# A change to a kernel

A Trainium2 kernel in raw Bass. Each change is traced through the code before it is run; then its result is given, and at the end why.

## The inputs

The reference program's inputs, by name, type and shape:

~~~text
x: float32 [8, 64, 64, 96]
L0_conv_in_proj_w: float32 [384, 96]
L0_conv_conv_w: float32 [192, 1, 3, 3]
L0_conv_conv_b: float32 [192]
L0_conv_x_proj_w: float32 [4, 38, 192]
L0_conv_dt_projs_w: float32 [4, 192, 6]
L0_conv_dt_projs_b: float32 [4, 192]
L0_conv_A_logs: float32 [768, 16]
L0_conv_Ds: float32 [768]
L0_conv_out_norm_w: float32 [192]
L0_conv_out_norm_b: float32 [192]
L0_conv_out_proj_w: float32 [96, 192]
L1_attn_Wqkv: float32 [96, 288]
L1_attn_bqkv: float32 [288]
L1_attn_Wff: float32 [96, 96]
L1_attn_bff: float32 [96]
L1_ffn_W1: float32 [384, 96]
L1_ffn_b1: float32 [384]
L1_ffn_W2: float32 [96, 384]
L1_ffn_b2: float32 [96]
~~~

## The kernel

This version passes the check below. Parts that the changes do not touch are left out, as marked.

~~~python
import concourse.bass as bass
from concourse import mybir
from contextlib import ExitStack
FP32 = mybir.dt.float32
BF16 = mybir.dt.bfloat16
FP16 = mybir.dt.float16
FP8 = mybir.dt.float8e5
ALU = mybir.AluOpType
ACT = mybir.ActivationFunctionType
ds = bass.ds
H = W = 64
L = H * W
C = 96
DI = 192
NSTATE = 16
RANK = 6
NK = 4
HEADS = 6
TILES = 3
SEG = 1024
NSEG = L // SEG
CH = 512
NCH = L // CH
SPLIT = 3
FF = 4 * C
PAD = H + 2
def at(ap, i):
    if isinstance(i, int):
        return ap[:, i]
    rest = "".join(f" d{n}" for n in range(len(ap.shape) - 2))
    if not rest:
        return ap[:, ds(i, 1)]
    names = rest.split()
    return ap[:, ds(i, 1)].rearrange(f"p o{rest} -> p (o {names[0]})" + "".join(" " + n for n in names[1:]))
def memory(nc, ctx):
    def sb(name, shape, dt=FP32):
        return ctx.enter_context(nc.sbuf_tensor(name, shape, dt))
    def ps(name, shape, dt=FP32):
        return ctx.enter_context(nc.psum_tensor(name, shape, dt))
    def sem(name):
        return ctx.enter_context(nc.semaphore(name))
    return sb, ps, sem
def phase1(nc, a, scan_in, gn, NP):
    ctx = ExitStack()
    with ctx:
# ... lines 46 to 87 left out
        NJ = TILES * NCH
        CHAIN = 5
        block = ctx.enter_context(nc.Block())
        @block.sync
        def _(sp):
            for dst, src in ((w_in[:, :, :], a["w_in_x"]), (gmat[:, :], a["gmat"]), (ident[:, :], a["ident"]),
                             (taps[:, :, :], a["taps"]), (cbias[:, :], a["conv_b"])):
                sp.dma_start(dst, src).then_inc(w_loaded, 16)
            sp.sem_inc(stored0, 32)
            sp.sem_inc(stored, 48)
            with sp.Fori(0, NP) as p:
                sp.wait_ge(proj_mm, p * NJ + 1)
                for i in range(2):
                    sp.dma_start(xin[:, i, :], a["xT"][:, ds((p * 2 + i) * L, L)]).then_inc(x_loaded, 16)
                for t in range(TILES):
                    q = p * TILES + t
                    sp.wait_ge(stored0, q * 16 + 32)
                    sp.wait_ge(silu_done, q * NCH + NCH + 4)
                    sp.wait_ge(flip_dve, q * 2 + 2)
                    sp.sem_inc(sp_tick, 1)
                    sp.wait_ge(flip_pool, q + 1)
                    for k in range(NK):
                        src = at(order[0][:, :, :], q % 2) if k == 0 else order[k][:, :]
                        dst = scan_in[ds((p * NK + k) * NSEG, NSEG), :, t, :].rearrange("s p j -> p s j")
                        sp.dma_start(dst, src.rearrange("p (s j) -> p s j", s=NSEG)).then_inc(stored0 if k == 0 else stored, 16)
            sp.wait_ge(pad_zeroed, 2)
            for s in range(2):
                for t in range(TILES):
                    sp.dma_start(scan_in[NP * NK * NSEG + s, :, t, :], zeros[:, :]).then_inc(zero_stored, 16)
            sp.wait_ge(zero_stored, 16 * 2 * TILES)
            sp.wait_ge(stored0, 16 * NP * TILES + 32)
            sp.wait_ge(stored, 48 * (NP * TILES + 1))
        @block.gpsimd
        def _(pool):
            nc.gpsimd.memset(padded[:, :, :, :], 0.0).then_inc(pad_zeroed, 1)
            nc.gpsimd.memset(zeros[:, :], 0.0).then_inc(pad_zeroed, 1)
            with pool.Fori(0, NP * TILES) as q:
                pool.wait_ge(silu_done, q * NCH + NCH + 4)
                pool.wait_ge(stored, q * 48 + 48)
                pool.sem_inc(pool_tick, 1)
                nc.gpsimd.tensor_copy(order[2][:, ::-1], at(order[0][:, :, :], q % 2)).then_inc(flip_pool, 1)
        @block.vector
        def _(dve):
            nc.vector.memset(eps[:, :], 1e-5).then_inc(diag_made, 1)
            dve.wait_ge(w_loaded, 80)
            for c in range(2):
                for tap in range(9):
                    nc.vector.tensor_scalar(diag[:, c, tap, :], ident[:, :], taps[:, c, tap:tap + 1], None,
                                            ALU.mult).then_inc(diag_made, 1)
            dve.sem_inc(proj_mm, 1)
            with dve.Fori(0, NP) as p:
                dve.wait_ge(x_loaded, p * 32 + 32)
                for i in range(2):
                    for c in range(NCH):
                        last = nc.vector.bn_stats(bst[:, i, c, :], xin[:, i, c * CH:(c + 1) * CH])
                last.then_inc(small, 1)
                dve.wait_ge(small, p * CHAIN + 1)
                dve.sem_inc(dve_tick, 1)
                for i in range(2):
                    last = nc.vector.bn_aggr(mv[:, i, :], bst[:, i, :, :].rearrange("p c s -> p (c s)"))
                last.then_inc(small, 1)
                dve.wait_ge(stat_mm, p * 2 + 1)
                nc.vector.tensor_copy(gmean[:, :], pstat[:, 0, :]).then_inc(small, 1)
                dve.wait_ge(small, p * CHAIN + 3)
                nc.vector.tensor_tensor(dev[:, :], mv[:, :, 0], gmean[:, :], ALU.subtract).then_inc(small, 1)
                dve.wait_ge(small, p * CHAIN + 4)
                nc.vector.tensor_tensor(dev[:, :], dev[:, :], dev[:, :], ALU.mult).then_inc(gn_done, 1)
                dve.wait_ge(gn_done, p * 3 + 1)
                nc.vector.tensor_tensor(wvar[:, :], dev[:, :], mv[:, :, 1], ALU.add).then_inc(small, 1)
                dve.wait_ge(sd_done, p + 1)
                nc.vector.reciprocal(gn[:, 0, ds(p * 2, 2)], gsd[:, :]).then_inc(gn_done, 1)
                dve.wait_ge(gn_done, p * 3 + 2)
                nc.vector.scalar_tensor_tensor(gn[:, 1, ds(p * 2, 2)], gmean[:, :], -1.0, gn[:, 0, ds(p * 2, 2)],
                                               ALU.mult, ALU.mult).then_inc(gn_done, 1)
                for t in range(TILES):
                    q = p * TILES + t
                    dve.wait_ge(silu_done, q * NCH + NCH + 4)
                    dve.wait_ge(stored, q * 48 + 48)
                    x0 = at(order[0][:, :, :], q % 2).rearrange("p (h w) -> p w h", h=H)
                    nc.vector.tensor_copy(order[1][:, :].rearrange("p (w h) -> p w h", w=W), x0).then_inc(flip_dve, 1)
                    dve.wait_ge(flip_dve, q * 2 + 1)
                    nc.vector.tensor_copy(order[3][:, :], order[1][:, ::-1]).then_inc(flip_dve, 1)
        @block.scalar
        def _(act):
            act.wait_ge(pad_zeroed, 1)
            act.sem_inc(proj_out, 3)
            act.sem_inc(silu_done, 4)
            with act.Fori(0, NP) as p:
                act.wait_ge(stat_mm, p * 2 + 2)
                act.wait_ge(diag_made, 1)
                nc.scalar.activation(gsd[:, :], pstat[:, 1, :], ACT.Sqrt, bias=eps[:, :]).then_inc(sd_done, 1)
                act.wait_ge(gn_done, p * 3 + 3)
                for i in range(2):
                    nc.scalar.activation(xin[:, i, :], xin[:, i, :], ACT.Identity, bias=gn[:, 1, ds(p * 2 + i, 1)],
                                         scale=gn[:, 0, ds(p * 2 + i, 1)]).then_inc(normed, 1)
                for j in range(NJ):
                    t, c = divmod(j, NCH)
                    act.wait_ge(proj_mm, p * NJ + j + 2)
                    if c == 0:
                        act.wait_ge(conv_mm, p * NJ + NCH * (t + 1))
                    nc.scalar.activation(padded[:, t, 1 + 8 * c:9 + 8 * c, 1:W + 1],
                                         pproj[:, j % 3, :].rearrange("p (h w) -> p h w", w=W),
                                         ACT.Identity).then_inc(proj_out, 1)
                for j in range(NJ):
                    t, c = divmod(j, NCH)
                    act.wait_ge(conv_mm, p * NJ + NJ + j + 1)
                    if c == 0:
                        act.wait_ge(stored0, (p * TILES + t) * 16 + 16)
                    nc.scalar.activation(at(order[0][:, :, :], (p * TILES + t) % 2)[:, c * CH:(c + 1) * CH],
                                         pconv[:, j % 4, :], ACT.Silu,
                                         bias=cbias[:, t // 2:t // 2 + 1]).then_inc(silu_done, 1)
        @block.tensor
        def _(pe):
            pe.wait_ge(w_loaded, 80)
            pe.wait_ge(diag_made, 19)
            pe.sem_inc(conv_mm, NJ)
            with pe.Fori(0, NP) as p:
                pe.wait_ge(small, p * CHAIN + 2)
                nc.tensor.matmul(pstat[:, 0, :], gmat[:, :], mv[:, :, 0], start=True, stop=True).then_inc(stat_mm, 1)
                pe.wait_ge(small, p * CHAIN + 5)
                nc.tensor.matmul(pstat[:, 1, :], gmat[:, :], wvar[:, :], start=True, stop=True).then_inc(stat_mm, 1)
                pe.wait_ge(normed, p * 2 + 2)
                for j in range(NJ):
                    t, c = divmod(j, NCH)
                    pe.wait_ge(proj_out, p * NJ + j + 1)
                    cols = slice(c * CH, (c + 1) * CH)
                    if t < 2:
                        last = nc.tensor.matmul(pproj[:, j % 3, :], w_in[:, 0, :], xin[:, t, cols], start=True, stop=True)
                    else:
                        nc.tensor.matmul(pproj[:, j % 3, :], w_in[:, 1, :], xin[:, 0, cols], start=True, stop=False)
                        last = nc.tensor.matmul(pproj[:, j % 3, :], w_in[:, 2, :], xin[:, 1, cols], start=False, stop=True)
                    last.then_inc(proj_mm, 1)
                for j in range(NJ):
                    t, c = divmod(j, NCH)
                    if c == 0:
                        pe.wait_ge(proj_out, p * NJ + NCH * (t + 1) + 3)
                    pe.wait_ge(silu_done, p * NJ + j + 1)
                    for tap in range(9):
                        dy, dx = divmod(tap, 3)
                        last = nc.tensor.matmul(pconv[:, j % 4, :], diag[:, t // 2, tap, :],
                                                padded[:, t, 8 * c + dy:8 * c + dy + 8, dx:dx + W],
                                                start=(tap == 0), stop=(tap == 8))
                    last.then_inc(conv_mm, 1)
def phase2(nc, a, scan_in, scan_out, NP):
    NS = NP * NK * NSEG
    LEAD = 3
    RING = 4
    FIRST_USES = 2 + TILES + LEAD
    Z_AT = 2
    PROJECT_AT = (4, 6)
    DT_AT = 7
    SPLIT_AT = (11, 13, 15)
    STEP_USES = TILES * (NSTATE + 1) + len(PROJECT_AT)
    HN, HP, HY, HS = 1, 4, 4, 2
    def uses_before(s, t, n, kind, last):
        extra = sum(1 for at_ in PROJECT_AT if at_ < n) if last else 0
        return s * STEP_USES + t * (NSTATE + 1) + (FIRST_USES + n + (n > Z_AT) + extra + (kind != "C"))
    ctx = ExitStack()
    with ctx:
        sb, ps, sem = memory(nc, ctx)
        x = sb("x", [128, 2, TILES, SEG])
        dt = sb("dt", [128, 2 * TILES, SEG])
        dtx = sb("dtx", [128, 2 * TILES, SEG])
        partsB = sb("partsB", [SPLIT * 32, 2, SEG], BF16)
        partsC = sb("partsC", [SPLIT * 32, 2, SEG], BF16)
        xdbl = sb("xdbl", [96, SEG])
        hi = sb("hi", [96, SEG], BF16)
        mid = sb("mid", [96, SEG], BF16)
        lo = sb("lo", [96, SEG], BF16)
        rest = sb("rest", [96, SEG])
        tail = sb("tail", [128, SEG])
        relu = sb("relu", [128, SEG])
        dA = sb("dA", [128, RING, SEG])
        h = sb("h", [128, RING, SEG])
        Cb = sb("Cb", [128, RING, SEG])
        prod = sb("prod", [128, RING, SEG])
        ybuf = sb("ybuf", [128, SEG])
        state = sb("state", [128, TILES * NSTATE])
        sel = sb("sel", [96, TILES, NSTATE, 128], BF16)
        ident = sb("ident", [128, 128])
        wx = sb("wx", [128, TILES, 96])
        wdt = sb("wdt", [2 * RANK, 128])
        bdt = sb("bdt", [128, NK * TILES])
        Aneg = sb("Aneg", [128, NK * TILES * NSTATE])
        bc = ps("bc", [128, 2, SEG])
        shared = ps("shared", [128, SEG])
        ysum = ps("ysum", [128, SEG])
        c_loaded = sem("c_loaded")
        a_ready = sem("a_ready")
        x_loaded = sem("x_loaded")
        wx_loaded = sem("wx_loaded")
        wdt_loaded = sem("wdt_loaded")
        parts_loaded = sem("parts_loaded")
        bc_ready = sem("bc_ready")
        shared_full = sem("shared_full")
        shared_free = sem("shared_free")
        hi_done = sem("hi_done")
        split_done = sem("split_done")
        sp_self = sem("sp_self")
        sp_done = sem("sp_done")
        dt_done = sem("dt_done")
        dtx_done = sem("dtx_done")
        exp_done = sem("exp_done")
        u_done = sem("u_done")
        scan_done = sem("scan_done")
        st_done = sem("st_done")
        p_done = sem("p_done")
        y_done = sem("y_done")
        y_evac = sem("y_evac")
        y_stored = sem("y_stored")
        block = ctx.enter_context(nc.Block())
        @block.sync
        def _(sp):
            for dst, src in ((sel[:, :, :, :], a["sel"]), (ident[:, :], a["ident"]), (bdt[:, :], a["dt_b"]),
                             (Aneg[:, :], a["A_logs"])):
                sp.dma_start(dst, src).then_inc(c_loaded, 16)
            def load_x(s, slot):
                sp.dma_start(at(x[:, :, :, :], slot), scan_in[ds(s, 1), :, :, :].rearrange("o p t j -> p (o t) j")
                             ).then_inc(x_loaded, 16)
            def order_of(s):
                return (s // NSEG) % NK
            def load_wx(s):
                sp.dma_start(wx[:, :, :], a["wx"][ds(order_of(s), 1), :, :, :].rearrange("o p t m -> p (o t) m")
                             ).then_inc(wx_loaded, 16)
            def load_wdt(q):
                sp.dma_start(wdt[:, :], a["wdt"][ds(order_of(q // TILES) * TILES + q % TILES, 1), :, :]
                             .rearrange("o p m -> (o p) m")).then_inc(wdt_loaded, 16)
            def stack_parts(slot):
                for part, src in enumerate((hi, mid, lo)):
                    for dst, row in ((partsB, 32), (partsC, 64)):
                        sp.dma_start(at(dst[32 * part:32 * part + 32, :, :], slot), src[row:row + 32, :]
                                     ).then_inc(parts_loaded, 16)
            load_x(0, 0)
            load_wx(0)
            load_wdt(0)
            sp.sem_inc(y_stored, 32)
            sp.wait_ge(x_loaded, 16)
            load_x(1, 1)
            sp.wait_ge(shared_full, 1)
            load_wx(1)
            sp.wait_ge(split_done, 3)
            stack_parts(0)
            for q in range(TILES):
                sp.wait_ge(shared_full, 2 + q)
                load_wdt(q + 1)
            sp.wait_ge(parts_loaded, 96)
            sp.wait_ge(split_done, 6)
            stack_parts(1)
            with sp.Fori(0, NS) as s:
                sp.wait_ge(dtx_done, s * TILES + TILES)
                sp.wait_ge(shared_full, s * STEP_USES + FIRST_USES)
                sp.wait_ge(x_loaded, s * 16 + 32)
                load_x(s + 2, s % 2)
                load_wx(s + 2)
                with sp.Fori(0, TILES) as t:
                    q = s * TILES + t
                    sp.wait_ge(shared_full, uses_before(s, t, Z_AT, "z", False) + 1)
                    load_wdt(q + 4)
                    sp.wait_ge(y_evac, q + 2)
                    sp.dma_start(scan_out[ds(s, 1), :, ds(t, 1), :].rearrange("o p t j -> (o p) (t j)"), ybuf[:, :]
                                 ).then_inc(y_stored, 16)
                sp.wait_ge(split_done, s * 3 + 9)
                stack_parts(s % 2)
            sp.wait_ge(x_loaded, 16 * (NS + 2))
            sp.wait_ge(wx_loaded, 16 * (NS + 2))
            sp.wait_ge(wdt_loaded, 16 * (NS * TILES + 4))
            sp.wait_ge(parts_loaded, 96 * (NS + 2))
            sp.wait_ge(y_stored, 16 * (NS * TILES + 2))
        @block.tensor
        def _(pe):
            def project(slot, halves=(0, 1)):
                for half in halves:
                    cols = slice(half * CH, half * CH + CH)
                    for t in range(TILES):
                        rhs = at(x[:, :, t, :], slot)[:, cols]
                        last = nc.tensor.matmul(shared[0:96, cols], wx[:, t, :], rhs,
                                                start=(t == 0), stop=(t == TILES - 1))
                last.then_inc(shared_full, 1)
            def spread_dt():
                for half in range(2):
                    cols = slice(half * CH, half * CH + CH)
                    last = nc.tensor.matmul(shared[:, cols], wdt[:, :], xdbl[0:2 * RANK, cols], start=True, stop=True)
                last.then_inc(shared_full, 1)
            def broadcast(parts, out, q, n):
                kind, slot = q % TILES, (q // TILES) % 2
                for half in range(2):
                    cols = slice(half * CH, half * CH + CH)
                    last = nc.tensor.matmul(out[:, cols], at(sel[:, :, n, :], kind), at(parts[:, :, cols], slot),
                                            start=True, stop=True)
                return last
            pe.sem_inc(y_done, HY - 1)
            pe.wait_ge(c_loaded, 64)
            pe.wait_ge(wx_loaded, 16)
            pe.wait_ge(x_loaded, 16)
            project(0)
            for half in range(2):
                nc.tensor.matmul(ysum[:, half * CH:half * CH + CH], ident[:, :],
                                 x[:, 0, 0, half * CH:half * CH + CH], start=True, stop=False)
            for t in range(TILES):
                pe.wait_ge(wdt_loaded, 16 + 16 * t)
                pe.wait_ge(shared_free, 1 + t)
                spread_dt()
            pe.wait_ge(wx_loaded, 32)
            pe.wait_ge(x_loaded, 32)
            pe.wait_ge(shared_free, 1 + TILES)
            project(1)
            pe.wait_ge(parts_loaded, 96)
            for n in range(LEAD):
                pe.wait_ge(shared_free, 2 + TILES + n)
                broadcast(partsC, shared, 0, n).then_inc(shared_full, 1)
                if n >= 2:
                    pe.wait_ge(scan_done, n - 1 + HN)
                broadcast(partsB, bc[:, n % 2, :], 0, n).then_inc(bc_ready, 1)
            def add_product(n):
                for half in range(2):
                    cols = slice(half * CH, half * CH + CH)
                    last = nc.tensor.matmul(ysum[:, cols], ident[:, :], prod[:, n % RING, cols],
                                            start=(n == 0), stop=(n == NSTATE - 1))
                last.then_inc(y_done, 1)
            def tile(s, t, last):
                q = s * TILES + t
                for n in range(NSTATE):
                    ahead = n + LEAD
                    qa, na = (q, ahead) if ahead < NSTATE else (q + 1, ahead - NSTATE)
                    if ahead == NSTATE:
                        pe.wait_ge(parts_loaded, s * 96 + 192)
                    pe.wait_ge(shared_free, uses_before(s, t, n, "C", last))
                    broadcast(partsC, shared, qa, na).then_inc(shared_full, 1)
                    pe.wait_ge(scan_done, q * NSTATE + (n + 2 + HN))
                    broadcast(partsB, bc[:, na % 2, :], qa, na).then_inc(bc_ready, 1)
                    if n == Z_AT:
                        pe.wait_ge(wdt_loaded, q * 16 + 64)
                        pe.wait_ge(shared_free, uses_before(s, t, n, "z", last))
                        spread_dt()
                    if last and n in PROJECT_AT:
                        pe.wait_ge(wx_loaded, s * 16 + 48)
                        pe.wait_ge(x_loaded, s * 16 + 48)
                        pe.wait_ge(shared_free, uses_before(s, t, n, "projection", last))
                        project(s % 2, (PROJECT_AT.index(n),))
                    pe.wait_ge(p_done, q * NSTATE + (n + HP))
                    if n == 1:
                        pe.wait_ge(y_evac, q + 1)
                    add_product((n - 1) % NSTATE)
            with pe.Fori(0, NS) as s:
                with pe.Fori(0, TILES - 1) as t:
                    tile(s, t, False)
                tile(s, TILES - 1, True)
            pe.wait_ge(p_done, NS * TILES * NSTATE + HP)
            add_product(NSTATE - 1)
        @block.scalar
        def _(act):
            nc.scalar.preload_act_table_set("natural_log_exp_and_others")
            act.wait_ge(c_loaded, 64)
            nc.scalar.activation(Aneg[:, :], Aneg[:, :], ACT.Exp).then_inc(a_ready, 1)
            act.wait_ge(a_ready, 1)
            nc.scalar.activation(Aneg[:, :], Aneg[:, :], ACT.Copy, scale=-1.0).then_inc(a_ready, 1)
            act.wait_ge(a_ready, 2)
            act.sem_inc(st_done, HS)
            def take_projection(cols=slice(0, SEG)):
                nc.scalar.activation(xdbl[:, cols], shared[0:96, cols], ACT.Copy).then_inc(shared_free, 1)
            def take_z(q):
                col = ((q // (NSEG * TILES)) % NK) * TILES + q % TILES
                nc.scalar.activation(tail[:, :], shared[:, :], ACT.Abs, bias=bdt[:, ds(col, 1)]).then_inc(sp_self, 1)
                nc.scalar.activation(relu[:, :], shared[:, :], ACT.Relu, bias=bdt[:, ds(col, 1)]).then_inc(shared_free, 1)
            def tail_exp(q):
                act.wait_ge(sp_self, q * 2 + 1)
                nc.scalar.activation(tail[:, :], tail[:, :], ACT.Exp, scale=-1.0).then_inc(sp_self, 1)
            def tail_ln(q):
                act.wait_ge(sp_self, q * 2 + 2)
                nc.scalar.activation(tail[:, :], tail[:, :], ACT.Ln, bias=1.0).then_inc(sp_done, 1)
            def take_y(q):
                act.wait_ge(y_done, q * NSTATE + HY)
                act.wait_ge(y_stored, q * 16 + 16)
                nc.scalar.activation(ybuf[:, :], ysum[:, :], ACT.Copy).then_inc(y_evac, 1)
            def decay(q, n):
                col = ((q // (NSEG * TILES)) % NK) * (TILES * NSTATE) + (q % TILES) * NSTATE + n
                nc.scalar.activation(dA[:, n % RING, :], at(dt[:, :, :], q % (2 * TILES)),
                                     ACT.Exp, scale=Aneg[:, ds(col, 1)]).then_inc(exp_done, 1)
            def take_c(n):
                nc.scalar.activation(Cb[:, n % RING, :], shared[:, :], ACT.Copy).then_inc(shared_free, 1)
            act.wait_ge(shared_full, 1)
            take_projection()
            act.wait_ge(shared_free, 1)
            nc.scalar.activation(hi[:, :], xdbl[:, :], ACT.Copy).then_inc(hi_done, 1)
            for q in range(TILES):
                act.wait_ge(shared_full, 2 + q)
                if q:
                    act.wait_ge(dt_done, q)
                take_z(q)
                tail_exp(q)
                tail_ln(q)
            act.wait_ge(shared_full, 2 + TILES)
            act.wait_ge(split_done, 3)
            take_projection()
            act.wait_ge(shared_free, 2 + TILES)
            act.wait_ge(parts_loaded, 96)
            nc.scalar.activation(hi[:, :], xdbl[:, :], ACT.Copy).then_inc(hi_done, 1)
            act.wait_ge(dt_done, 1)
            for n in range(LEAD):
                decay(0, n)
                act.wait_ge(shared_full, 3 + TILES + n)
                take_c(n)
            def tile(s, t, last):
                q = s * TILES + t
                for n in range(NSTATE):
                    ahead = n + LEAD
                    qa, na = (q, ahead) if ahead < NSTATE else (q + 1, ahead - NSTATE)
                    if ahead == NSTATE:
                        act.wait_ge(dt_done, q + 2)
                    act.wait_ge(scan_done, q * NSTATE + (n + HN))
                    decay(qa, na)
                    if n == 1:
                        take_y(q)
                    if n - 1 == Z_AT:
                        act.wait_ge(shared_full, uses_before(s, t, n - 1, "z", last) + 1)
                        act.wait_ge(dt_done, q + TILES)
                        take_z(q + TILES)
                    if last and n - 1 in PROJECT_AT:
                        half = PROJECT_AT.index(n - 1)
                        act.wait_ge(shared_full, uses_before(s, t, n - 1, "projection", last) + 1)
                        act.wait_ge(split_done, s * 3 + 6)
                        take_projection(slice(half * CH, half * CH + CH))
                    act.wait_ge(shared_full, uses_before(s, t, n, "C", last) + 1)
                    act.wait_ge(p_done, q * NSTATE + (n + HP))
                    take_c(na)
                    if n % 2:
                        act.wait_ge(scan_done, q * NSTATE + (n + 1 + HN))
                        nc.scalar.activation(
                            state[:, ds(t * NSTATE + (n - 1), 2)],
                            h[:, (n - 1) % RING:(n - 1) % RING + 2, SEG - 1:SEG].rearrange("p n o -> p (n o)"),
                            ACT.Copy).then_inc(st_done, 1)
                    if n == Z_AT + 2:
                        tail_exp(q + TILES)
                    if n == Z_AT + 4:
                        tail_ln(q + TILES)
                    if last and n == PROJECT_AT[1] + 1:
                        act.wait_ge(shared_free, uses_before(s, t, n, "C", last))
                        act.wait_ge(parts_loaded, s * 96 + 192)
                        nc.scalar.activation(hi[:, :], xdbl[:, :], ACT.Copy).then_inc(hi_done, 1)
            with act.Fori(0, NS) as s:
                with act.Fori(0, TILES - 1) as t:
                    tile(s, t, False)
                tile(s, TILES - 1, True)
            take_y(NS * TILES)
        @block.vector
        def _(dve):
            dve.sem_inc(scan_done, HN)
            def tile(q, t, first_segment):
                dve.wait_ge(dtx_done, q + 1)
                for n in range(NSTATE):
                    dve.wait_ge(bc_ready, q * NSTATE + (n + 1))
                    nc.vector.tensor_tensor(bc[:, n % 2, :], bc[:, n % 2, :], at(dtx[:, :, :], q % (2 * TILES)),
                                            ALU.mult).then_inc(u_done, 1)
                    dve.wait_ge(exp_done, q * NSTATE + (n + 1))
                    dve.wait_ge(p_done, q * NSTATE + (n - 3 + HP))
                    dve.wait_ge(st_done, q * (NSTATE // 2) + (n // 2 - 1 + HS))
                    dve.wait_ge(u_done, q * NSTATE + (n + 1))
                    nc.vector.tensor_tensor_scan(h[:, n % RING, :], dA[:, n % RING, :], bc[:, n % 2, :],
                                                 0.0 if first_segment else state[:, ds(t * NSTATE + n, 1)],
                                                 ALU.mult, ALU.add).then_inc(scan_done, 1)
            with dve.Fori(0, NP * NK) as order:
                with dve.Fori(0, TILES) as t:
                    tile(order * (NSEG * TILES) + t, t, True)
                with dve.Fori(1, NSEG) as seg:
                    with dve.Fori(0, TILES) as t:
                        tile((order * NSEG + seg) * TILES + t, t, False)
            dve.wait_ge(p_done, NS * TILES * NSTATE + HP)
            dve.wait_ge(st_done, NS * TILES * NSTATE // 2 + HS)
            dve.sem_inc(scan_done, 1)
        @block.gpsimd
        def _(pool):
            nc.gpsimd.memset(prod[:, RING - 1, :], 0.0).then_inc(p_done, HP)
            def split(step, parts=3):
                if parts in (0, 3):
                    nc.gpsimd.tensor_tensor(mid[:, :], xdbl[:, :], hi[:, :], ALU.subtract).then_inc(split_done, 1)
                if parts in (1, 3):
                    nc.gpsimd.tensor_tensor(rest[:, :], xdbl[:, :], hi[:, :], ALU.subtract).then_inc(split_done, 1)
                if parts in (2, 3):
                    pool.wait_ge(split_done, step * 3 + 2)
                    nc.gpsimd.tensor_tensor(lo[:, :], rest[:, :], mid[:, :], ALU.subtract).then_inc(split_done, 1)
            def make_dt(q):
                nc.gpsimd.tensor_tensor(at(dt[:, :, :], q % (2 * TILES)), tail[:, :], relu[:, :], ALU.add
                                        ).then_inc(dt_done, 1)
            def make_dtx(q, xs, xt):
                pool.wait_ge(dt_done, q + 1)
                nc.gpsimd.tensor_tensor(at(dtx[:, :, :], q % (2 * TILES)), at(dt[:, :, :], q % (2 * TILES)),
                                        at(x[:, :, :, :].rearrange("p s t j -> p (s t) j"), xs * TILES + xt),
                                        ALU.mult).then_inc(dtx_done, 1)
            pool.wait_ge(hi_done, 1)
            split(0)
            for q in range(TILES):
                pool.wait_ge(sp_done, q + 1)
                make_dt(q)
                make_dtx(q, 0, q)
            pool.wait_ge(parts_loaded, 96)
            pool.wait_ge(hi_done, 2)
            split(1)
            def tile(s, t, last):
                q = s * TILES + t
                for n in range(NSTATE):
                    pool.wait_ge(exp_done, q * NSTATE + (n + 2))
                    pool.wait_ge(y_done, q * NSTATE + (n - 3 + HY))
                    pool.wait_ge(scan_done, q * NSTATE + (n + 1 + HN))
                    nc.gpsimd.tensor_tensor(prod[:, n % RING, :], h[:, n % RING, :], Cb[:, n % RING, :],
                                            ALU.mult).then_inc(p_done, 1)
                    if n == DT_AT:
                        pool.wait_ge(sp_done, q + (TILES + 1))
                        make_dt(q + TILES)
                    if n == DT_AT + 2:
                        pool.wait_ge(x_loaded, s * 16 + 32)
                        make_dtx(q + TILES, (s + 1) % 2, t)
                    if last and n in SPLIT_AT:
                        part = SPLIT_AT.index(n)
                        if part == 0:
                            pool.wait_ge(parts_loaded, s * 96 + 192)
                            pool.wait_ge(hi_done, s + 3)
                        split(s + 2, part)
            with pool.Fori(0, NS) as s:
                with pool.Fori(0, TILES - 1) as t:
                    tile(s, t, False)
                tile(s, TILES - 1, True)
def phase3(nc, a, scan_in, scan_out, x1T, gn, NP):
    ctx = ExitStack()
    with ctx:
        sb, ps, sem = memory(nc, ctx)
        y = [sb(f"p3_y{k}", [128, L]) for k in range(NK)]
        xc = sb("p3_xc", [128, L])
        acc = sb("p3_acc", [128, TILES, L])
        x = sb("p3_x", [C, 2, L])
        Ds = sb("p3_Ds", [128, TILES, NK])
        Dsum = sb("p3_Dsum", [128, TILES])
        w_z = sb("p3_w_z", [C, 3, 128])
        wo = sb("p3_wo", [128, TILES, C])
        norm = sb("p3_norm", [128, 2, TILES])
        meanw = sb("p3_meanw", [128, TILES, 2])
        spread = sb("p3_spread", [2, TILES, 128])
        eps = sb("p3_eps", [2, 1])
        mrow = sb("p3_mrow", [2, CH])
        sdrow = sb("p3_sdrow", [2, CH])
        rrow = sb("p3_rrow", [2, CH])
        d = sb("p3_d", [128, TILES, CH])
        sq = sb("p3_sq", [128, TILES, CH])
        gate = sb("p3_gate", [128, TILES, CH])
        xn = sb("p3_xn", [C, 2, CH])
        xo = sb("p3_xo", [C, 2, CH])
        pwide = ps("p3_pwide", [128, TILES, CH])
        pz = ps("p3_pz", [128, 2, CH])
        pout = ps("p3_pout", [C, 2, CH])
        prow = ps("p3_prow", [2, CH])
        w_loaded = sem("p3_w_loaded")
        y_loaded = sem("p3_y_loaded")
        x_loaded = sem("p3_x_loaded")
        setup = sem("p3_setup")
        pair_sum = sem("p3_pair_sum")
        pe_tick = sem("p3_pe_tick")
        acc_step = sem("p3_acc_step")
        x_used = sem("p3_x_used")
        row_mm = sem("p3_row_mm")
        wide_mm = sem("p3_wide_mm")
        z_mm = sem("p3_z_mm")
        out_mm = sem("p3_out_mm")
        mrow_done = sem("p3_mrow_done")
        d_done = sem("p3_d_done")
        sq_done = sem("p3_sq_done")
        sd_done = sem("p3_sd_done")
        r_done = sem("p3_r_done")
        dn_done = sem("p3_dn_done")
        aff_done = sem("p3_aff_done")
        xn_done = sem("p3_xn_done")
        silu_done = sem("p3_silu_done")
        g_done = sem("p3_g_done")
        xo_done = sem("p3_xo_done")
        stored = sem("p3_stored")
        block = ctx.enter_context(nc.Block())
        cols = lambda c: ds(c * CH, CH)
        @block.sync
        def _(sp):
            for dst, src in ((Ds[:, :, :], a["Ds"]), (w_z[:, :, :], a["w_in_z"]), (wo[:, :, :], a["wo"]),
                             (norm[:, :, :], a["norm"]), (meanw[:, :, :], a["meanw"]), (spread[:, :, :], a["spread"])):
                sp.dma_start(dst, src).then_inc(w_loaded, 16)
            sp.sem_inc(stored, 16)
            with sp.Fori(0, NP) as p:
                sp.wait_ge(xo_done, p * NCH + 1)
                for i in range(2):
                    sp.dma_start(x[:, i, :], a["xT"][:, ds((p * 2 + i) * L, L)]).then_inc(x_loaded, 16)
                for t in range(TILES):
                    sp.wait_ge(acc_step, (p * TILES + t) * 3 + 1)
                    for dst, src in ((xc, (scan_in, 0)), (y[0], (scan_out, 0)), (y[3], (scan_out, 3)),
                                     (y[1], (scan_out, 1)), (y[2], (scan_out, 2))):
                        from_ = src[0][ds((p * NK + src[1]) * NSEG, NSEG), :, t, :].rearrange("s p j -> p s j")
                        sp.dma_start(dst[:, :].rearrange("p (s j) -> p s j", s=NSEG), from_).then_inc(y_loaded, 16)
                with sp.Fori(0, NCH) as c:
                    sp.wait_ge(xo_done, p * NCH + c + 2)
                    for i in range(2):
                        sp.dma_start(x1T[:, ds((p * 2 + i) * L + c * CH, CH)], xo[:, i, :]).then_inc(stored, 16)
            sp.wait_ge(stored, 32 * NP * NCH + 16)
        @block.gpsimd
        def _(pool):
            with pool.Fori(0, NP) as p:
                with pool.Fori(0, TILES) as t:
                    q = p * TILES + t
                    pool.wait_ge(y_loaded, q * 80 + 80)
                    nc.gpsimd.tensor_tensor(y[1][:, :], y[1][:, :], y[3][:, ::-1], ALU.add).then_inc(pair_sum, 1)
                with pool.Fori(0, NCH) as c:
                    g = p * NCH + c
                    pool.wait_ge(aff_done, g * TILES + TILES)
                    pool.wait_ge(silu_done, g * TILES + TILES)
                    nc.gpsimd.tensor_tensor(gate[:, :, :], gate[:, :, :], sq[:, :, :], ALU.mult).then_inc(g_done, 1)
        @block.vector
        def _(dve):
            nc.vector.memset(eps[:, :], 1e-5).then_inc(setup, 1)
            dve.wait_ge(w_loaded, 96)
            nc.vector.tensor_reduce(Dsum[:, :], Ds[:, :, :], mybir.AxisListType.X, ALU.add).then_inc(setup, 1)
# ... lines 701 to 731 left out
        def _(act):
            act.wait_ge(setup, 1)
            with act.Fori(0, NP) as p:
                act.wait_ge(x_loaded, p * 32 + 32)
                with act.Fori(0, NCH) as c:
                    g = p * NCH + c
                    for i in range(2):
                        nc.scalar.activation(xn[:, i, :], x[:, i, cols(c)], ACT.Identity, bias=gn[:, 1, ds(p * 2 + i, 1)],
                                             scale=gn[:, 0, ds(p * 2 + i, 1)]).then_inc(xn_done, 1)
                    act.wait_ge(row_mm, g * 2 + 1)
                    nc.scalar.activation(mrow[:, :], prow[:, :], ACT.Copy).then_inc(mrow_done, 1)
                    act.wait_ge(d_done, g + 1)
                    nc.scalar.activation(sq[:, :, :], d[:, :, :], ACT.Square).then_inc(sq_done, 1)
                    act.wait_ge(row_mm, g * 2 + 2)
                    nc.scalar.activation(sdrow[:, :], prow[:, :], ACT.Sqrt, bias=eps[:, :]).then_inc(sd_done, 1)
                    for t in range(TILES):
                        act.wait_ge(z_mm, g * TILES + (t + 1))
                        nc.scalar.activation(gate[:, t, :], pz[:, t % 2, :], ACT.Silu).then_inc(silu_done, 1)
                    act.wait_ge(dn_done, g + 1)
                    for t in range(TILES):
                        nc.scalar.activation(sq[:, t, :], d[:, t, :], ACT.Identity, bias=norm[:, 1, t:t + 1],
                                             scale=norm[:, 0, t:t + 1]).then_inc(aff_done, 1)
# ... lines 754 to 788 left out
def phase4(nc, a, x1T, gram, rstd, NG):
    PERI = NCH
# ... lines 791 to 814 left out
        def _(sp):
            sp.dma_start(ident[:, :], a["ident"]).then_inc(w_loaded, 16)
            sp.sem_inc(x_loaded, 16)
            with sp.Fori(0, NG) as g:
                sp.wait_ge(tok_mm, g + 1)
                sp.wait_ge(x_loaded, g * 16 + 16)
                sp.dma_start(at(xt[:, :, :], g % 2), x1T[:, ds(g * CH, CH)]).then_inc(x_loaded, 16)
            sp.wait_ge(x_loaded, 16 * (NG + 1))
        @block.vector
        def _(dve):
            nc.vector.memset(eps[:, :], 1e-5).then_inc(setup, 1)
            nc.vector.memset(xh[:, :, :, C:C + 1], 1.0).then_inc(setup, 1)
            dve.sem_inc(xh_done, 2)
            with dve.Fori(0, NG) as g:
                dve.wait_ge(tok_mm, g + 3)
                tok = at(ptok[:, :, 0:4 * C], g % 2).rearrange("p (j c) -> p j c", j=4)
                for j in range(4):
                    last = nc.vector.bn_stats(bst[:, j, :], tok[:, j, :])
                last.then_inc(chain, 1)
                dve.wait_ge(chain, g * 3 + 1)
                dve.sem_inc(dve_tick, 1)
                for j in range(4):
                    last = nc.vector.bn_aggr(mv[:, j, :], bst[:, j, :])
                last.then_inc(chain, 1)
                dve.wait_ge(sd_done, g + 1)
                nc.vector.reciprocal(at(rstd[:, :, :], g), sd[:, :]).then_inc(chain, 1)
                dve.wait_ge(chain, g * 3 + 3)
                dve.wait_ge(gram_mm, g + 1)
                for j in range(4):
                    last = nc.vector.tensor_scalar(at(xh[:, :, j, 0:C], g % 2), tok[:, j, :], mv[:, j, 0:1],
                                                   rstd[:, ds(g, 1), j], ALU.subtract, ALU.mult)
                last.then_inc(xh_done, 1)
        @block.scalar
        def _(act):
            act.wait_ge(setup, 1)
            act.sem_inc(gram_out, 1)
            with act.Fori(0, NG // PERI) as b:
                with act.Fori(0, PERI) as c:
                    g = b * PERI + c
                    act.wait_ge(chain, g * 3 + 2)
                    nc.scalar.activation(sd[:, :], mv[:, :, 1], ACT.Sqrt, bias=eps[:, :]).then_inc(sd_done, 1)
                act.wait_ge(gram_mm, b * PERI + PERI + 2)
                nc.scalar.activation(at(gram[:, :, :], b), pgram[:, 0:C + 1], ACT.Copy).then_inc(gram_out, 1)
        @block.tensor
        def _(pe):
            pe.wait_ge(w_loaded, 16)
            pe.wait_ge(setup, 2)
            pe.sem_inc(tok_mm, 2)
            pe.sem_inc(gram_mm, 2)
            def transpose(c):
                for j in range(4):
                    last = nc.tensor.transpose(ptok[:, c % 2, j * C:(j + 1) * C], xt[:, c % 2, j::4], ident[0:C, 0:C])
                last.then_inc(tok_mm, 1)
            def add_gram(c):
                for j in range(4):
                    block_j = xh[:, c % 2, j, :]
                    last = nc.tensor.matmul(pgram[:, 0:C + 1], block_j, block_j, start=(c == 0 and j == 0),
                                            stop=(c == PERI - 1 and j == 3))
                last.then_inc(gram_mm, 1)
            with pe.Fori(0, NG // PERI) as b:
                pe.wait_ge(gram_out, b + 1)
                for c in range(PERI):
                    g = b * PERI + c
                    pe.wait_ge(x_loaded, g * 16 + 32)
                    pe.wait_ge(xh_done, g + 1)
                    transpose(c)
                    if c:
                        pe.wait_ge(xh_done, g + 2)
                        add_gram(c - 1)
                pe.wait_ge(xh_done, b * PERI + (PERI + 2))
                add_gram(PERI - 1)
# ... lines 886 to 908 left out
        def _(sp):
            for dst, src in ((ident[:, :], a["ident"]), (wq[:, :], a["wq"]), (wk[:, :], a["wk"]), (wv[:, :], a["wv"]),
                             (wff[:, :], a["wff"]), (bff[C:C + 1, :], a["bff"]), (heads[:, :], a["heads"]),
                             (center[:, :], a["center"])):
                sp.dma_start(dst, src).then_inc(w_loaded, 16)
            sp.wait_ge(w_loaded, 128)
        @block.vector
        def _(dve):
            dve.wait_ge(w_loaded, 128)
            nc.vector.memset(att[:, :, :], 0.0).then_inc(setup, 1)
            dve.wait_ge(setup, 1)
            for b in range(NB):
                last = nc.vector.tensor_copy(att[0:C, b, 0:C], ident[0:C, 0:C])
            last.then_inc(setup, 1)
            with dve.Fori(0, NB) as b:
                dve.wait_ge(setup, b + 2)
                nc.vector.tensor_copy(one[:, :], at(gram[:, :, :], b)).then_inc(taken, 1)
                dve.wait_ge(mm, b * 5 + 1)
                nc.vector.tensor_copy(work[:, 0, :], pw[:, 0:C]).then_inc(out, 1)
                dve.wait_ge(mm, b * 5 + 2)
                nc.vector.tensor_tensor(work[0:C, 1, :], heads[:, :], pw[0:C, 0:C], ALU.mult).then_inc(out, 1)
                dve.wait_ge(mm, b * 5 + 3)
                nc.vector.tensor_copy(work[0:C, 2, :], pw[0:C, 0:C]).then_inc(out, 1)
                dve.wait_ge(mm, b * 5 + 4)
                nc.vector.tensor_copy(work[:, 3, :], pw[:, 0:C]).then_inc(out, 1)
                dve.wait_ge(out, b * 5 + 4)
                nc.vector.tensor_tensor(at(att[C:C + 1, :, 0:C], b), work[C:C + 1, 3, :], bff[C:C + 1, :], ALU.add
                                        ).then_inc(row_out, 1)
                dve.wait_ge(mm, b * 5 + 5)
                nc.vector.tensor_copy(at(att[0:C, :, C:2 * C], b), pw[0:C, 0:C]).then_inc(out, 1)
                dve.sem_inc(setup, 1)
        @block.tensor
        def _(pe):
            pe.wait_ge(w_loaded, 128)
            with pe.Fori(0, NB) as b:
                pe.wait_ge(taken, b + 1)
                nc.tensor.matmul(pw[:, 0:C], one[:, :], wk[:, :], start=True, stop=True).then_inc(mm, 1)
                pe.wait_ge(out, b * 5 + 1)
                nc.tensor.matmul(pw[0:C, 0:C], wv[:, :], work[:, 0, :], start=True, stop=True).then_inc(mm, 1)
                pe.wait_ge(out, b * 5 + 2)
                nc.tensor.matmul(pw[0:C, 0:C], work[0:C, 1, :], wff[:, :], start=True, stop=True).then_inc(mm, 1)
                pe.wait_ge(out, b * 5 + 3)
                nc.tensor.matmul(pw[:, 0:C], wq[:, :], work[0:C, 2, :], start=True, stop=True).then_inc(mm, 1)
                pe.wait_ge(out, b * 5 + 4)
                nc.tensor.matmul(pw[0:C, 0:C], center[:, :], work[0:C, 3, :], start=True, stop=True).then_inc(mm, 1)
                pe.wait_ge(out, b * 5 + 5)
# ... lines 955 to 1015 left out
        def _(sp):
            for dst, src in ((ident[:, :], a["ident"]), (w1[:, :], a["w1"]), (w2[:, :, :], a["w2"]), (b1[:, :], a["b1"]),
                             (b2[:, :], a["b2"].to_broadcast([128, C]))):
                sp.dma_start(dst, src).then_inc(w_loaded, 16)
            def load(g, slot):
                sp.dma_start(xt[0:C, slot, :], x1T[:, ds(g * CH, CH)]).then_inc(x_loaded, 16)
            sp.wait_ge(setup, 1)
            sp.sem_inc(stored, 32)
            load(0, 0)
            sp.wait_ge(x_loaded, 16)
            load(1, 1)
            with sp.Fori(0, NG // 2) as i:
                for u in range(2):
                    g = i * 2 + u
                    sp.wait_ge(att_mm, g + 1)
                    sp.wait_ge(x_loaded, g * 16 + 32)
                    load((g + 2) % NG, u)
                    sp.wait_ge(res_done, g + 2)
                    sp.wait_ge(stored, g * 16 + 32)
                    sp.dma_start(tokens[ds(g, 1), :, :, :].rearrange("o p j c -> (o p) j c"), res[:, u, :, :]
                                 ).then_inc(stored, 16)
            sp.wait_ge(x_loaded, 16 * (NG + 2))
            sp.wait_ge(stored, 16 * (NG + 2))
        @block.gpsimd
        def _(pool):
            pool.wait_ge(setup, 10)
            pool.sem_inc(ob_done, 1)
            pool.sem_inc(res_done, 1)
            with pool.Fori(0, NG // 2) as i:
                for u in range(2):
                    g = i * 2 + u
                    pool.wait_ge(res_done, g + 1)
                    pool.wait_ge(o_done, g + 2)
                    nc.gpsimd.tensor_tensor(ob16[:, :, :], o16[:, :, :], b2q[:, :, :], ALU.add).then_inc(ob_done, 1)
                    pool.wait_ge(stored, g * 16 + 16)
                    pool.wait_ge(ob_done, g + 2)
                    nc.gpsimd.tensor_tensor(res[:, u, :, :], ob16[:, :, :], at(t2[:, :, :, :], g % 4), ALU.add
                                            ).then_inc(res_done, 1)
# ... lines 1054 to 1121 left out
            def deviation(g):
                act.wait_ge(chain, g * 3 + 2)
                nc.scalar.activation(sd[:, :], mv[:, :, 1], ACT.Sqrt, bias=eps[:, :]).then_inc(sd_done, 1)
# ... lines 1125 to 1199 left out
def build(nc, a, out):
    B = out.shape[0]
    NP = B // 2
    NS = NP * NK * NSEG
    NG = B * NCH
    scan_in = nc.dram_tensor("scan_in", [NS + 2, 128, TILES, SEG], FP32).ap()
    scan_out = nc.dram_tensor("scan_out", [NS, 128, TILES, SEG], FP32).ap()
    x1T = nc.dram_tensor("x1T", [C, B * L], FP32).ap()
    keep = ExitStack()
    with keep:
        gn = keep.enter_context(nc.sbuf_tensor("gn", [C, 2, B], FP32))
# ... lines 1211 to 1213 left out
        gram = keep.enter_context(nc.sbuf_tensor("gram", [C + 1, B, C + 1], FP32))
        rstd = keep.enter_context(nc.sbuf_tensor("rstd", [128, NG, 4], FP32))
        att = keep.enter_context(nc.sbuf_tensor("att", [C + 1, B, 2 * C], FP32))
# ... lines 1217 to 1219 left out
def kernel(**inputs):
# ... lines 1221 to 1225 left out
    B = f["x"].shape[0]
    f32 = np.float32
    def halves(w):
        z = np.zeros_like(w)
        return np.concatenate([w, z], -1), np.concatenate([z, w], -1)
    def tile_rows(w):
        return np.stack([w[:128], w[:128], np.concatenate([w[128:], w[128:]], 0)], 1)
    def in_proj(w):
        return np.stack([w[:128].T, *halves(w[128:].T)], 1)
    lay = {}
    lay["xT"] = f["x"].reshape(B * L, C).T
# ... lines 1237 to 1286 left out
    for name, v in lay.items():
        arrays[f"in_{name}"] = np.ascontiguousarray(v)
        aps[name] = nc.dram_tensor(f"in_{name}", v.shape, mybir.dt.from_np(v.dtype), kind="ExternalInput").ap()
    out = nc.dram_tensor("out_0", (B, H, W, C), FP32, kind="ExternalOutput").ap()
    build(nc, aps, out)
    r = run_bass_kernel_spmd(nc, [arrays], core_ids=[0])
    return r.results[0]["out_0"]
~~~

## The check

Each version is built for the chip and then run in the instruction-level simulator with its race detector on. The run must end, and the outputs must be finite and agree with the reference within bounds. A version can fail by a data race, a semaphore race, a deadlock, NaN or inf, wrong values, a read of memory that it has not written, or a refusal by the build. The simulator fills memory that was never written with NaN and refuses most reads of bytes that still belong to an earlier tile. The race detector takes semaphore waits and drains, with what follows from them, as order. Queue order serves between TensorE's matmuls and transposes, except in the row-tile case below; on another engine it does not order a compute instruction's write after an earlier compute instruction's read, whatever the distance. It also counts as data races, when nothing orders them, two engines on one PSUM bank and 32-partition quadrant, reads included; two matmuls from different row tiles of one tiling mode into one bank and quadrant; and two Pool instructions in which different Q7 cores both read or both write the same 16 partitions, the cores being counted from each operand's start partition. A wait on an engine's compute instruction covers its earlier compute instructions. Most reads of SBUF or PSUM bytes last written under another tensor's name are refused, padding included.

## Change 1, to the kernel above

~~~diff
--- before.py
+++ after.py
@@ -231,14 +231,17 @@
 def phase2(nc, a, scan_in, scan_out, NP):
     NS = NP * NK * NSEG
     LEAD = 3
+    LEAD_C = 4
     RING = 4
-    FIRST_USES = 2 + TILES + LEAD
+    FIRST_USES = 2 + TILES + LEAD_C
     Z_AT = 2
     PROJECT_AT = (4, 6)
     DT_AT = 7
     SPLIT_AT = (11, 13, 15)
     STEP_USES = TILES * (NSTATE + 1) + len(PROJECT_AT)
     HN, HP, HY, HS = 1, 4, 4, 2
+    def unit(q, n):
+        return (q, n) if n < NSTATE else (q + 1, n - NSTATE)
     def uses_before(s, t, n, kind, last):
         extra = sum(1 for at_ in PROJECT_AT if at_ < n) if last else 0
         return s * STEP_USES + t * (NSTATE + 1) + (FIRST_USES + n + (n > Z_AT) + extra + (kind != "C"))
@@ -392,9 +395,11 @@
             pe.wait_ge(shared_free, 1 + TILES)
             project(1)
             pe.wait_ge(parts_loaded, 96)
-            for n in range(LEAD):
+            for n in range(LEAD_C):
                 pe.wait_ge(shared_free, 2 + TILES + n)
                 broadcast(partsC, shared, 0, n).then_inc(shared_full, 1)
+                if n == LEAD:
+                    break
                 if n >= 2:
                     pe.wait_ge(scan_done, n - 1 + HN)
                 broadcast(partsB, bc[:, n % 2, :], 0, n).then_inc(bc_ready, 1)
@@ -407,14 +412,16 @@
             def tile(s, t, last):
                 q = s * TILES + t
                 for n in range(NSTATE):
-                    ahead = n + LEAD
-                    qa, na = (q, ahead) if ahead < NSTATE else (q + 1, ahead - NSTATE)
-                    if ahead == NSTATE:
+                    pe.wait_ge(scan_done, q * NSTATE + (n + 2 + HN))
+                    broadcast(partsB, bc[:, (n + LEAD) % 2, :], *unit(q, n + LEAD)).then_inc(bc_ready, 1)
+                    if n + LEAD_C == NSTATE:
                         pe.wait_ge(parts_loaded, s * 96 + 192)
                     pe.wait_ge(shared_free, uses_before(s, t, n, "C", last))
-                    broadcast(partsC, shared, qa, na).then_inc(shared_full, 1)
-                    pe.wait_ge(scan_done, q * NSTATE + (n + 2 + HN))
-                    broadcast(partsB, bc[:, na % 2, :], qa, na).then_inc(bc_ready, 1)
+                    broadcast(partsC, shared, *unit(q, n + LEAD_C)).then_inc(shared_full, 1)
+                    pe.wait_ge(p_done, q * NSTATE + (n + HP))
+                    if n == 1:
+                        pe.wait_ge(y_evac, q + 1)
+                    add_product((n - 1) % NSTATE)
                     if n == Z_AT:
                         pe.wait_ge(wdt_loaded, q * 16 + 64)
                         pe.wait_ge(shared_free, uses_before(s, t, n, "z", last))
@@ -424,10 +431,6 @@
                         pe.wait_ge(x_loaded, s * 16 + 48)
                         pe.wait_ge(shared_free, uses_before(s, t, n, "projection", last))
                         project(s % 2, (PROJECT_AT.index(n),))
-                    pe.wait_ge(p_done, q * NSTATE + (n + HP))
-                    if n == 1:
-                        pe.wait_ge(y_evac, q + 1)
-                    add_product((n - 1) % NSTATE)
             with pe.Fori(0, NS) as s:
                 with pe.Fori(0, TILES - 1) as t:
                     tile(s, t, False)
@@ -483,19 +486,18 @@
             act.wait_ge(parts_loaded, 96)
             nc.scalar.activation(hi[:, :], xdbl[:, :], ACT.Copy).then_inc(hi_done, 1)
             act.wait_ge(dt_done, 1)
-            for n in range(LEAD):
-                decay(0, n)
+            for n in range(LEAD_C):
                 act.wait_ge(shared_full, 3 + TILES + n)
                 take_c(n)
+                if n < LEAD:
+                    decay(0, n)
             def tile(s, t, last):
                 q = s * TILES + t
                 for n in range(NSTATE):
-                    ahead = n + LEAD
-                    qa, na = (q, ahead) if ahead < NSTATE else (q + 1, ahead - NSTATE)
-                    if ahead == NSTATE:
+                    if n + LEAD == NSTATE:
                         act.wait_ge(dt_done, q + 2)
                     act.wait_ge(scan_done, q * NSTATE + (n + HN))
-                    decay(qa, na)
+                    decay(*unit(q, n + LEAD))
                     if n == 1:
                         take_y(q)
                     if n - 1 == Z_AT:
@@ -508,8 +510,8 @@
                         act.wait_ge(split_done, s * 3 + 6)
                         take_projection(slice(half * CH, half * CH + CH))
                     act.wait_ge(shared_full, uses_before(s, t, n, "C", last) + 1)
-                    act.wait_ge(p_done, q * NSTATE + (n + HP))
-                    take_c(na)
+                    act.wait_ge(p_done, q * NSTATE + (n + 1 + HP))
+                    take_c(unit(q, n + LEAD_C)[1])
                     if n % 2:
                         act.wait_ge(scan_done, q * NSTATE + (n + 1 + HN))
                         nc.scalar.activation(
@@ -552,7 +554,6 @@
                     with dve.Fori(0, TILES) as t:
                         tile((order * NSEG + seg) * TILES + t, t, False)
             dve.wait_ge(p_done, NS * TILES * NSTATE + HP)
-            dve.wait_ge(st_done, NS * TILES * NSTATE // 2 + HS)
             dve.sem_inc(scan_done, 1)
         @block.gpsimd
         def _(pool):
@@ -585,7 +586,6 @@
             def tile(s, t, last):
                 q = s * TILES + t
                 for n in range(NSTATE):
-                    pool.wait_ge(exp_done, q * NSTATE + (n + 2))
                     pool.wait_ge(y_done, q * NSTATE + (n - 3 + HY))
                     pool.wait_ge(scan_done, q * NSTATE + (n + 1 + HN))
                     nc.gpsimd.tensor_tensor(prod[:, n % RING, :], h[:, n % RING, :], Cb[:, n % RING, :],
~~~

### Trace

1. The hunks in order.
 - Constants: `LEAD_C = 4`, `FIRST_USES` 8 → 9, helper `unit`. They feed thresholds on `shared_full` and `shared_free`.
 - PE prologue: four C broadcasts into `shared`, three B broadcasts into `bc`.
 - PE tile: B(n+3) first, then C(n+4), then `add_product`, then z and projection. The `parts_loaded` wait moves to n=12.
 - ACT prologue: `take_c(n)` before `decay(n)`, with four `take_c`.
 - ACT tile: `take_c` is for unit n+4 and waits on `p_done` one higher.
 - DVE tail: the final `st_done` wait is removed.
 - Pool tile: the `exp_done` wait is removed.

2. Use counts of `shared`. The prologue uses are project(0)=1, three z=4, project(1)=5, C0..C3=9, which equals `FIRST_USES`. At q=0: C at n=0 has 9 before it, n=1 has 10, n=2 has 11, z at n=2 has 9+2+1=12, and C at n=3 has 9+3+1=13. In the last tile the projection at n=4 has 9+4+1+0+1=15 above the tile base: C0, C1, C2, z, C3, C4 are six, so 15. C at n=5 has 9+5+1+1=16, and C at n=7 has 9+7+1+2=19. C at n=15 has 27 above the tile base, and its increment makes 28 = 9+17+2, the next base. PE still issues C, z, projection in that order, and ACT takes z or a projection at the next iteration before its C. All counts agree.

3. Do SP's thresholds still protect `wx` and `x`? `sp.wait_ge(shared_full, s * STEP_USES + FIRST_USES)` is 9 at s=0, reached by C3, after project(1). At s=1 it is 62, after both projections of step 0. `load_wx(s + 2)` is therefore safe. Reaching 9 needs C3, whose `shared_free` 8 comes from `take_c(2)`, and none of these needs SP's step 0 loads.

4. Prologue progress. C0 waits `shared_free` 5; ACT does `take_c(0)`, then `decay(0)`. B2 waits `scan_done` 2, that is scan 0, which needs B0, `decay(0)`, Pool's first `dtx` and initial credits. C3 waits 8, from `take_c(2)`. The `break` comes after C3, so `bc_ready` is 3. `take_c(3)` fills fresh `Cb` slot 3. No cycle.

5. `bc` reuse. Iteration n writes slot (n+3)%2 after `scan_done` n+2+HN, meaning scan n+1, the previous user of that parity. At n=0 B3 goes to slot 1 after scan 1; at n=8 B11 goes to slot 1 after scan 9; at n=15 unit 18 goes to slot 0 after scan 16. NSTATE is even, so parity carries over the tile edge. `bc` takes 4 banks, `shared` 2, `ysum` 2, so no bank is shared between tensors.

6. Does Pool still see `Cb` written, without its `exp_done` wait? Pool waits for scan n; DVE's scan n follows `dve.wait_ge(exp_done, q * NSTATE + (n + 1))`, so `decay(n)` has finished. On ACT `take_c(n)` now always precedes `decay(n)`. Units 0 to 2 do so in the prologue. For unit 3, `take_c` is in the prologue and `decay` in iteration 0. For unit 4, `take_c` is in iteration 0 and `decay` in iteration 1. For unit 16, they are in iterations 12 and 13. A wait on ACT's decay covers its earlier instructions; the Trainium skill's PSUM page likewise calls ScalarE's queue strict FIFO. The read is ordered.

7. Does the opposite direction hold? `take_c` of unit n+4 overwrites slot n%4, last read by product n. Its wait is `p_done` q*16+n+1+4, which is product n after the initial 4. At n=0 that is 5; at n=15 of the last tile it is NS*48+4, exactly the total. Tight, but met.

8. Could that later wait lock ACT? Product n needs scan n and `y_done` n+1, given by `add_product` in PE iteration n-3. Scan n needs `decay(n)` (ACT iteration n-3), B(n) (PE iteration n-3), product n-4, and state copies up to ACT iteration n-3. All are earlier. PE iteration n waits for scan n+1, whose sources are ACT and PE iteration n-2 at the latest. For n=15, scan 16 needs seven state copies (2+7=9), the last in ACT iteration 13, which needs product 13 and C of PE iteration 13. `dt_done` q+2 and `dtx_done` q+2 come from earlier tiles. The order is acyclic.

9. The moved `add_product`. At n=0 it needs only `p_done` 4, the memset, and gives `y_done` 4, which `take_y(0)` wants in ACT iteration 1. At n=1 PE waits `y_evac` q+1 from that `take_y`, which ACT issues before its C waits of iteration 1. `start` on product 0 follows the evacuation. At n=2 z comes after the add and touches `shared` only.

10. Parts. C first crosses into tile q+1 at n=12, and the `parts_loaded` wait is there; B crosses at n=13, after it in PE order. The stack of step s-1 waits on `y_evac` 3s+1, available in ACT iteration 1 of step s, and on splits of step s-1, so n=12 of step s can be reached. Overwriting slot (s-1)%2 follows `take_y(3s)`, hence `y_done` from the next step's first iteration, past all old readers.

11. Other things the removed Pool wait gave. `make_dt(q+3)` overwrites the `dt` slot of tile q-3; `sp_done` q+4 follows `tail_ln(q+3)` on ACT, well after those decays. `dtx` of tile q-3 was read by DVE, covered by `scan_done`. `prod` reuse is covered by `y_done`, and `h` by the scan wait and `p_done`.

12. The removed DVE wait. PE's last iteration needs `scan_done` NS*48+2, one above HN plus all scans, given by the final `sem_inc`. DVE reaches it after `p_done` NS*48+4. Would keeping `st_done` matter? The last state copy follows ACT's `shared_full` wait for the C issued after that very B, so the old wait would now close a cycle; its removal breaks it. The last product needs PE iteration 12 only, so `p_done` fills.

13. Can the extra increment race? It follows the last product, hence the last scan's increment, so increments stay in one order and no threshold can be met by a different one. ACT's last state wait, NS*48+1, stands after `shared_full` from PE's post-increment C, so it is after the increment. ACT's earlier decay wait, NS*48, is unordered with the extra increment but can only first be met by scan 14. A detector demanding more there is the residual risk. The final `take_y` and SP's `y_evac` wait cover the last state copy.

14. `hi` at n=7 waits 19 above base, which includes the second projection take. `xdbl` is overwritten after `shared_full` of the projection, past `spread_dt` at n=2, and after `split_done`. No operand changes engine or memory, and no buffer grows.

15. Weighing: no fault was found. The riskiest access is Pool's read of `Cb` without its own ACT wait, closed by DVE's `exp_done` wait plus `take_c` before `decay`. Next comes the final `scan_done` increment, closed by the `p_done` wait. The forecast is a pass.

Verdict before the run: it passes the check (chance of passing: 85 in 100).

### Result

The version passed the check.

## Why change 1 passed

A near version deadlocked:

~~~text
DeadlockException: Deadlock detected!
simulate(): machine quiescent with 9 timeline(s) still parked — deadlock:
  Core 0: PE waits for DVE, DVE waits for ACT, ACT waits for PE.
  The program has branches, so an instruction said to be still to come may never run.
  Core 0: PE is stuck at I-2203 (Matmult, kernel.py:378): scan_done (Sem138) is 3073 and must be >= 3074. DVE I-3539 (EventSemaphore) would add 1, but DVE is stuck at it.
  Core 0: DVE is stuck at I-3539 (EventSemaphore): st_done (Sem139) is 1537 and must be >= 1538. ACT I-2366 (Activation, kernel.py:517) adds 1 on each pass of its loop, and ACT is stuck in that loop at I-3038; 15 more instructions would add to it.
[cut]
~~~

From that version to this one:

~~~diff
--- before.py
+++ after.py
@@ -555,5 +555,4 @@
                         tile((order * NSEG + seg) * TILES + t, t, False)
             dve.wait_ge(p_done, NS * TILES * NSTATE + HP)
-            dve.wait_ge(st_done, NS * TILES * NSTATE // 2 + HS)
             dve.sem_inc(scan_done, 1)
         @block.gpsimd
~~~

The place most likely to break was the tail. PE's last iteration waits for `scan_done` at `q * NSTATE + (n + 2 + HN)`. The near version's message gives this as 3074, so NS is 64. The scans plus `HN` give only 3073, and the missing one is `dve.sem_inc(scan_done, 1)`.

In the near version that increment stood behind `st_done` at 1538, the last state copy. The message shows 1537. ACT issues that copy after `act.wait_ge(shared_full, ...)` for iteration 15. PE now issues the matching C broadcast after the B broadcast, behind its wait for 3074. The message names the circle PE, DVE, ACT, but not ACT's semaphore; `shared_full` is likely.

In the kernel before the change the same `st_done` wait was harmless. There PE issued `broadcast(partsC, shared, qa, na)` before the `scan_done` wait, so the last copy did not need the extra increment.

With the wait gone, the increment needs only `p_done` at 3076, which the last product supplies without PE's or ACT's iteration 15. `Cb` also stays ordered: DVE's `exp_done` wait covers `take_c(n)`, now ahead of `decay(n)` on ACT, and Pool waits for the scan.

The deciding rule, that no engine may wait on work behind an increment of its own that it issues only after that wait, comes from the code and the message.

The trace in hindsight. The forecast was right. Step 12 decided it: it derived that keeping the `st_done` wait "would now close a cycle", and the near version's message shows exactly that, with `scan_done` 3073 against 3074 and `st_done` 1537 against 1538. Steps 6 and 7 closed the other main risk, the `Cb` read and its overwrite.



The doubt left in step 13, ACT's decay wait at NS*48 = 3072 being unordered with the extra increment, is settled for this checker by the pass: no semaphore race was reported. All `scan_done` increments come from DVE in order, and 3072 is reached at scan 14. The result says nothing about that point on a chip; not run.

To carry over. When a change swaps the order in which a producer issues two pieces of work around a wait, recheck the last iteration: any closing increment that satisfies that wait must not itself stand behind a consumer of the work now issued later.
